# A change to a kernel

A Trainium2 kernel in raw Bass. Each change is traced through the code before it is run; then its result is given, and at the end why.

## The inputs

From the reference program:

~~~python
kernel_name = 'mk_adaln_attn_ffn_d1_seqx_r8_79da38'
~~~

The reference program's inputs, by name, type and shape:

~~~text
x: float32 [8, 128, 512]
itok_Bx16_0_63: int32 [8, 16]
itok_B_207_1644: int32 [8]
itok_B_1_14: int32 [8]
L0_cond_Wq: float32 [4096, 512]
L0_cond_Wk: float32 [1024, 512]
L0_cond_Wv: float32 [1024, 512]
L0_cond_Wo: float32 [512, 4096]
L0_cond_q_norm_w: float32 [128]
L0_cond_k_norm_w: float32 [128]
L0_cond_k_cache: float32 [64, 32, 8, 128]
L0_cond_v_cache: float32 [64, 32, 8, 128]
L0_attn_w_gate: float32 [1376, 512]
L0_attn_w_up: float32 [1376, 512]
L0_attn_w_down: float32 [512, 1376]
L0_cond2_weight: float32 [16, 512, 512]
L0_ffn_packed_w: int32 [131072]
L0_ffn_packed_b: int32 [256]
L0_ffn_scale_w: float32 []
L0_ffn_scale_b: float32 []
~~~

## The kernel

This version passes the check below. Parts that the changes do not touch are left out, as marked.

~~~python
import math
from contextlib import ExitStack
import concourse.bass as bass
from concourse import mybir
F32 = mybir.dt.float32
F32R = mybir.dt.float32r
BF16 = mybir.dt.bfloat16
I32 = mybir.dt.int32
U32 = mybir.dt.uint32
U16 = mybir.dt.uint16
ALU = mybir.AluOpType
ACT = mybir.ActivationFunctionType
P = 128
B, S, DM = 8, 128, 512
D, HQ, HK = 128, 32, 8
REP = HQ // HK
PAGES, PSIZE, NPP = 64, 32, 16
L = NPP * PSIZE
KEYS = L + S
HALF = KEYS // 2
NK = DM // P
NC = L // P
NJ = KEYS // P
GQ = REP * D
GW = GQ + 2 * D
STEPS = HK * B
EPS = 1e-6
SOFTMAX_SCALE = float(D) ** -0.5
NEG = -1e30
# ... lines 30 to 34 left out
TWO_PI = (6.28125, 0.0019350051879882812, 3.0199157663446503e-07)
PI = 3.141592653589793
Q_CALLS = 3
W_PIECES = [(slice(0, 2), slice(0, GQ)), (slice(2, NK), slice(0, GQ)), (slice(0, NK), slice(GQ, GW))]
WO_HALVES = [slice(0, REP // 2), slice(REP // 2, REP)]
# ... lines 40 to 46 left out
STEP_SIZES = (650.0, 900.0, 1200.0)
AIM = 7.5
WU_ON_DVE = (2, 3)
WG_AT = {STEPS - 7: 0, STEPS - 6: 3, STEPS - 5: 1, STEPS - 4: 2}
ALL_ADDED = STEPS
# ... lines 52 to 58 stand in the diff
C_ID, C_INV, C_PART, C_LANE, C_RANK = 0, 128, 192, 193, 194
C_KEY = C_RANK + TOP
C_ALL = C_KEY + L
def live(s):
    return 0 <= s < STEPS
def wait(eng, sem, n):
    if n > 0:
        eng.wait_ge(sem, n)
# ... lines 67 to 70 left out
def product3(pe, out, left, right, start, stop):
    pe.matmul(out, left[0], right[0], start=start, stop=False)
    pe.matmul(out, left[0], right[1], start=False, stop=False)
    return pe.matmul(out, left[1], right[0], start=False, stop=stop)
def adaln_attn_ffn(nc, xt, xn, lens, pages, ids, wqkv, wo, qw, kw, kc, vc, wg, wu, wd, wa, pw, pb, scales,
                   consts, out):
    with ExitStack() as whole:
        def semaphore(name):
            return whole.enter_context(nc.semaphore(name))
        def tensors(stack):
            return lambda name, shape, dt=F32: stack.enter_context(nc.sbuf_tensor(name, shape, dt))
        sb = tensors(whole)
        acc = sb("acc", [P, B, DM])
        cst = sb("cst", [P, C_KEY])
        ident = cst[:, C_ID:C_ID + P]
        const_in = semaphore("const_in")
        pages_in = semaphore("pages_in")
        table_in = semaphore("table_in")
        key_in = semaphore("key_in")
# ... lines 90 to 92 left out
        wo_in = semaphore("wo_in")
# ... lines 94 to 99 left out
        wo_hi_done = semaphore("wo_hi_done")
        wo_lo_done = [semaphore(f"wo_lo_done{n}") for n in range(2)]
        setup_dve = semaphore("setup_dve")
# ... lines 103 to 108 stand in the diff
        q_chunks = semaphore("q_chunks")
        kv_projected = semaphore("kv_projected")
        q_copied = semaphore("q_copied")
        kv_copied = semaphore("kv_copied")
# ... lines 113 to 129 left out
        max_done = [semaphore(f"max_done{h}") for h in range(REP)]
# ... lines 131 to 147 left out
        with ExitStack() as phase1:
            sb = tensors(phase1)
            ps = lambda name, n: phase1.enter_context(nc.psum_tensor(name, [P, n], F32))
            proj_ps = ps("proj_ps", 512)
# ... lines 152 to 157 stand in the diff
            xt_hi = sb("xt_hi", [P, B, NK, S], F32R)
            xt_at = aligned(nc.sbuf_base)
            xt_lo = sb("xt_lo", [P, B, NK, S], F32R)
# ... lines 161 to 163 left out
            mask = sb("mask", [P, B, KEYS], BF16)
            rest_at = aligned(nc.sbuf_base)
            assert rest_at == weights_at + 4 * NK * FI * 4
            qa = sb("qa", [P, B, D])
            qb = sb("qb", [P, B, D])
            ka = sb("ka", [P, B, D])
            kb = sb("kb", [P, B, D])
            kg = sb("kg", [P, 2, NC, D])
            rot_q = sb("rot_q", [P, 2, REP, D])
            qk = sb("qk", [P, REP + 1, D])
# ... lines 174 to 180 left out
            probs = sb("probs", [P, 2, REP, KEYS])
            vg = sb("vg", [P, 2, NC, D])
            vn = sb("vn", [P, 4, D])
            v_hi = sb("v_hi", [P, 2, NJ, D], F32R)
            v_lo = sb("v_lo", [P, 2, NJ, D], F32R)
            wo_hi = sb("wo_hi", [P, REP, DM], F32R)
# ... lines 187 to 197 left out
            row_max = sb("row_max", [P, REP])
# ... lines 199 to 205 left out
            lens_f = sb("lens_f", [P, B])
            phase1_end = aligned(nc.sbuf_base)
            by_batch = lambda k: acc[:, k, :].rearrange("p (b f) -> p b f", b=B)
            angle, turns, sines, cosines = (by_batch(k) for k in (0, 1, 5, 6))
# ... lines 210 to 215 stand in the diff
        wd_in = semaphore("wd_in")
        wa_in = semaphore("wa_in")
# ... lines 218 to 261 left out
        with ExitStack() as phase2:
            sb = tensors(phase2)
            ps = lambda name, n: phase2.enter_context(nc.psum_tensor(name, [P, n], F32))
# ... lines 265 to 295 left out
            bias = place("bias", [DM])
# ... lines 297 to 318 left out
            HT_JOBS = [FCH[0:4], FCH[4:8], FCH[8:]]
# ... lines 320 to 348 left out
            with nc.Block() as block:
                @block.sync
                def _(sp):
# ... lines 352 to 410 left out
                def _(pool):
# ... lines 412 to 422 left out
                    def gather_k(s, b, g, chunks=range(NC)):
                        if b == 0 and g > 0:
                            hold([(place, s // 2 * (NC * 16)) for place in k_in + v_in])
                            pool.tensor_scalar(idx[:, :], idx[:, :], 1.0, None, ALU.add).then_inc(idx_ready, 1)
                        if chunks[0] == 0:
                            hold([(idx_ready, g + 1), (kc_turned, s if s >= FIRST else s - 1)])
                        for c in chunks:
                            pool.indirect_dma_start(
                                kg[:, b % 2, c, :], None, kc,
                                bass.IndirectOffsetOnAxis(ap=idx[:, b * NC + c:b * NC + c + 1], axis=0))\
                                .then_inc(k_in[b % 2], 16)
                    def gather_v(s, b, chunks=range(NC)):
                        if chunks[0] == 0:
                            hold([(v_lo_done, s - 1)])
                        for c in chunks:
                            pool.indirect_dma_start(
                                vg[:, b % 2, c, :], None, vc,
                                bass.IndirectOffsetOnAxis(ap=idx[:, b * NC + c:b * NC + c + 1], axis=0))\
                                .then_inc(v_in[b % 2], 16)
                    def split_v(s, b):
                        wait(pool, v_hi_done, s + 1)
                        pool.tensor_tensor(v_lo[:, b % 2, 0:NC, :], vg[:, b % 2, :, :],
                                           v_hi[:, b % 2, 0:NC, :].bitcast(F32), ALU.subtract)
                        pool.tensor_tensor(v_lo[:, b % 2, NC, :], vn[:, b % 4, :],
                                           v_hi[:, b % 2, NC, :].bitcast(F32), ALU.subtract).then_inc(v_lo_done, 1)
                    def norms(s, b):
                        wait(pool, squares_done, s + 1)
                        pool.tensor_tensor(ss_eps[:, :], ss[:, :], eps[:, :], ALU.add).then_inc(eps_added, 1)
                        wait(pool, eps_added, s + 1)
                        wait(pool, exp_done[REP - 1], s - 1)
                        pool.tensor_tensor(rstd[:, b % 2, :], ss_eps[:, :], power[:, :], ALU.pow)\
                            .then_inc(rstd_done, 1)
                    def step(s, b, g):
# ... lines 456 to 470 left out
                    def add_x(i):
# ... lines 472 to 477 left out
                        pool.tensor_tensor(x1s[t][:, :], x1s[t][:, :], xns[t][:, :], ALU.add).then_inc(x1_done, 1)
                    def add_bias(i):
                        t = own(i)
                        wait(pool, x1_done, i + 1)
                        pool.tensor_tensor(xns[t][:, :], x1s[t][:, :], bias[:, :], ALU.add).then_inc(x1b_done, 1)
# ... lines 483 to 487 left out
                    def add_int4(i):
# ... lines 489 to 491 left out
                        pool.tensor_tensor(acc[:, i, :], ys[t][:, :], xns[t][:, :], ALU.add).then_inc(res_done, 1)
# ... lines 493 to 500 left out
                    def add_bias_last():
                        wait(pool, x1_last_done, len(HALVES))
                        pool.tensor_tensor(xns[1][:, :], x1s[1][:, :], bias[:, :], ALU.add).then_inc(x1b_done, 1)
                    def last_tile(i):
                        y_lo(i - 2)
                        add_int4(i - 2)
                        add_x(i - 1)
                        add_bias(i - 1)
# ... lines 509 to 529 stand in the diff
                                    split_up(pool, k)
                    pool.drain()
                    front(2)
# ... lines 533 to 537 left out
                def _(pe):
                    def pair(hi, lo, at):
                        return hi[at], lo[at]
                    def project_q(s, b, g, ks):
# ... lines 542 to 548 stand in the diff
                        for k in ks:
                            last = product3(pe, proj_ps[:, :], (xt_hi[:, b, k, :], xt_lo[:, b, k, :]),
                                            (w_hi[:, k, 0:GQ], w_lo[:, k, 0:GQ]), k == 0, k == NK - 1)
                        last.then_inc(q_chunks, 1)
                    def project_kv(s, b, g, ks):
# ... lines 554 to 562 stand in the diff
                    def turn_cached_k(s, b):
                        wait(pe, p_lo_done[3], s - 1)
                        wait(pe, k_in[b % 2], (s // 2 + 1) * (NC * 16))
                        for c in range(NC):
                            last = pe.transpose(turn_ps[0][:, c * P:(c + 1) * P], kg[:, b % 2, c, :], ident)
                        last.then_inc(kc_turned, 1)
                    def turn_q(s, b):
                        wait(pe, p_lo_done[4], s - 1)
                        wait(pe, ropeq_done, s + 1)
                        for h in range(REP):
                            last = pe.transpose(turn_ps[1][:, h * P:(h + 1) * P], rot_q[:, b % 2, h, :], ident)
                        last.then_inc(q_turned, 1)
                    def turn_new_k(s):
                        wait(pe, kc_lo_done, s + 1)
                        wait(pe, ropek_done, s + 1)
                        pe.transpose(turn_ps[0][:, 0:P], rot_k[:, :], ident).then_inc(kn_turned, 1)
                    def scores(s, heads):
# ... lines 580 to 582 left out
                        for h in heads:
                            wait(pe, max_done[(h + 2) % REP], s if h < 2 else s + 1)
# ... lines 585 to 590 left out
                    def turn_probs(s, b, j):
# ... lines 592 to 598 left out
                        for h in range(REP):
                            last = pe.transpose(turn_ps[1 - j % 2][:, h * P:(h + 1) * P],
                                                probs[:, b % 2, h, j * P:(j + 1) * P], ident)
                        last.then_inc(p_turned[j], 1)
# ... lines 603 to 608 stand in the diff
                                        (pt_hi[:, at, :], pt_lo[:, at, :]), j == 0, j == NJ - 1)
                        if j == NJ - 1:
                            last.then_inc(valued, 1)
                    def project_o(s, b, g):
                        wait(pe, kv_copied, at_most(s + 4))
# ... lines 614 to 628 left out
                    def step(s, b, g):
# ... lines 630 to 737 left out
                    def turn_h(i, n):
# ... lines 739 to 749 left out
                        to = h_ps(i, n)
# ... lines 751 to 871 left out
                    def last_tile(i):
# ... lines 873 to 894 left out
                        turn_y_last(0)
                        int4(i - 1)
# ... lines 897 to 905 stand in the diff
                        late_step(s, s % B, s // B)
                    second_tile(1)
# ... lines 908 to 911 left out
                def _(act):
                    def split_w(g, n):
                        ks, cols = W_PIECES[n]
                        if g == 0:
                            act.wait_ge(w0_in[n], 16)
                        else:
                            wait(act, w_in, g * 16)
                        if n < 2:
                            wait(act, q_chunks, g * (B * Q_CALLS) - (0 if n else Q_CALLS - 1))
                        else:
                            wait(act, kv_projected, g * B)
                        act.activation(w_hi[:, ks, cols], w_raw[:, ks, cols], ACT.Copy).then_inc(w_hi_done[n], 1)
                    def split_wo(g):
# ... lines 925 to 936 stand in the diff
                        wait(act, squares_done, s)
                        act.activation(qk[:, 0:REP, :].rearrange("p h d -> p (h d)"), proj_ps[:, :], ACT.Copy)\
                            .then_inc(q_copied, 1)
# ... lines 940 to 947 stand in the diff
                        act.activation(v_hi[:, b % 2, 0:NC, :], vg[:, b % 2, :, :], ACT.Copy)
                        act.activation(v_hi[:, b % 2, NC, :], vn[:, b % 4, :], ACT.Copy).then_inc(v_hi_done, 1)
                    def squares(s):
                        wait(act, eps_added, s)
                        wait(act, q_copied, s + 1)
                        wait(act, kv_copied, s + 1)
                        for h in range(REP + 1):
                            last = act.activation(squared[:, h, :], qk[:, h, :], ACT.Square, accum_out=ss[:, h:h + 1])
                        last.then_inc(squares_done, 1)
                    def split_cached_k(s):
                        wait(act, kc_turned, s + 1)
                        act.activation(kt_hi[:, 0:L], turn_ps[0][:, :], ACT.Copy).then_inc(kc_hi_done, 1)
                    def split_q(s):
                        wait(act, q_turned, s + 1)
                        act.activation(qt_hi[:, :], turn_ps[1][:, :], ACT.Copy).then_inc(q_hi_done, 1)
                    def split_new_k(s):
                        wait(act, kn_turned, s + 1)
                        act.activation(kt_hi[:, L:KEYS], turn_ps[0][:, 0:P], ACT.Copy).then_inc(kn_hi_done, 1)
                    def exps(s, b, heads):
                        if heads[0] == 0:
                            wait(act, recip_done, s)
                        for h in heads:
                            wait(act, shift_done[h], s + 1)
                            row = probs[:, b % 2, h, :]
                            act.activation(row, row, ACT.Exp, bias=shift[:, h:h + 1],
                                           scale=rstd[:, b % 2, h:h + 1], accum_out=sums[:, h:h + 1])\
                                .then_inc(exp_done[h], 1)
                    def split_probs(s, b, j):
                        wait(act, p_turned[j], s + 1)
                        act.activation(pt_hi[:, (b + j) % 2, :], turn_ps[1 - j % 2][:, :], ACT.Copy)\
                            .then_inc(p_hi_done[j], 1)
                    def split_o(s):
                        wait(act, valued, s + 1)
                        act.activation(ot_hi[:, :], value_ps[:, :], ACT.Copy).then_inc(o_hi_done, 1)
                    def step(s, b, g):
# ... lines 983 to 990 left out
                        if live(s):
                            split_probs(s, b, 2)
                        if live(s + 1):
                            exps(s + 1, b1, (3,))
                        if s == TAIL + 1:
# ... lines 996 to 1002 stand in the diff
                        if s == TAIL + 1:
                            split_up(2)
                        if live(s):
                            split_probs(s, b, 4)
                        if s == TAIL + 1:
                            split_up(3)
                        if live(s + 3):
# ... lines 1010 to 1023 stand in the diff
                            split_o(s)
                        if live(s + 2):
                            split_new_k(s + 2)
# ... lines 1027 to 1034 left out
                        if next_w:
                            split_w(g + 1, 1)
                        if live(s + 1):
# ... lines 1038 to 1047 stand in the diff
                            split_w(g + 1, 2)
                        if live(s + 2):
                            exps(s + 2, b2, (0,))
# ... lines 1051 to 1056 left out
                    def split_gate(s):
                        k = WG_AT.get(s)
                        if k is not None:
                            act.wait_ge(wg_in[k // 2], 16)
                            act.wait_ge(kv_projected, WG_FREE[k])
                            act.activation(wg_hi[:, k, :], wg_raw[:, k, :], ACT.Copy).then_inc(wg_hi_done, 1)
                    def split_up(k):
                        act.wait_ge(wu_in, 16)
                        if k > 1:
                            act.wait_ge(max_done[REP - 1], STEPS)
                        act.activation(wu_hi[:, k, :], wu_raw[:, k, :], ACT.Copy).then_inc(wu_hi_done, 1)
# ... lines 1068 to 1073 stand in the diff
                        act.activation(c_sb[:, :], front_ps[i][:, :], ACT.Copy).then_inc(ct_copied, 1)
                        wait(act, ct_copied, i + 1)
                        act.activation(ct_hi[i % 2][:, :], c_sb[:, :], ACT.Copy).then_inc(ct_hi_done, 1)
# ... lines 1077 to 1084 left out
                    def copy_h(i, n):
                        t = own(i)
                        job, c, to = HT_JOBS[n], 4 * n, h_ps(i, n)
# ... lines 1088 to 1097 left out
                    def copy_down(i):
# ... lines 1099 to 1102 left out
                        act.activation(x1s[t][:, :], out_pss[t], ACT.Copy).then_inc(down_copied, 1)
                    def copy_x1(i):
# ... lines 1105 to 1107 left out
                        act.activation(x1s[t][:, :], turn_pss[t], ACT.Copy).then_inc(x1_copied, 1)
                    def copy_y(i):
# ... lines 1110 to 1113 left out
                        act.activation(ys[t][:, :], out_pss[t], ACT.Copy).then_inc(y_copied, 1)
                    def split_y(i):
                        t = own(i)
                        wait(act, y_turned, i + 1)
                        act.activation(ys[t][:, :], turn_pss[t], ACT.Copy).then_inc(yt_copied, 1)
                        wait(act, yt_copied, i + 1)
                        act.activation(yt_his[t][:, :], ys[t][:, :], ACT.Copy).then_inc(yt_hi_done, 1)
                    def scale_int4(i):
                        t = own(i)
                        wait(act, int4_done, i + 1)
                        act.activation(ys[t][:, :], out_pss[t], ACT.Copy, scale=scl[:, 0:1]).then_inc(int4_scaled, 1)
# ... lines 1125 to 1137 left out
                    def copy_y_last(half):
                        wait(act, adapted, B + half)
                        at = HALVES[half]
                        act.activation(ys[1][:, at], adapted_last_ps[half], ACT.Copy).then_inc(y_copied, 1)
                    def round_y_last(half):
                        wait(act, y_turned, B + half)
                        at = HALVES[half]
                        act.activation(yt_his[1][:, at], turn_last_ps[half], ACT.Copy).then_inc(yt_hi_done, 1)
                    def last_tile(i):
# ... lines 1147 to 1158 left out
                        round_y_last(0)
                        scale_int4(i - 1)
# ... lines 1161 to 1174 stand in the diff
                    act.wait_ge(scales_in, 2 * 16)
                    for i in range(1, B - 1):
# ... lines 1177 to 1179 left out
                def _(dve):
                    links = [0]
                    def link(instruction):
                        links[0] += 1
                        instruction.then_inc(setup_dve, 1)
                        dve.wait_ge(setup_dve, links[0])
                    def split_w(g, n):
                        ks, cols = W_PIECES[n]
                        wait(dve, w_hi_done[n], g + 1)
                        dve.tensor_tensor(w_lo[:, ks, cols], w_raw[:, ks, cols], w_hi[:, ks, cols].bitcast(F32),
                                          ALU.subtract).then_inc(w_lo_done[n], 1)
                    def split_wo(g, n):
                        hs = WO_HALVES[n]
                        wait(dve, wo_hi_done, g + 1)
                        dve.tensor_tensor(wo_lo[:, hs, :], wo_raw[:, hs, :], wo_hi[:, hs, :].bitcast(F32), ALU.subtract)\
                            .then_inc(wo_lo_done[n], 1)
                    def over_heads(table):
                        return table.unsqueeze(1).broadcast_to((P, REP, table.shape[-1]))
# ... lines 1198 to 1204 stand in the diff
                        q = qk[:, 0:REP, :]
                        dve.tensor_tensor(rot_q[:, b % 2, :, :], q, over_heads(qa[:, b, :]), ALU.mult)
                        dve.tensor_tensor(rot_b[:, 0:REP, lo], q[:, :, hi], over_heads(qb[:, b, lo]), ALU.mult)
                        dve.tensor_tensor(rot_b[:, 0:REP, hi], q[:, :, lo], over_heads(qb[:, b, hi]), ALU.mult)\
                            .then_inc(ropeq_parts, 1)
                    def add_q(s, b):
                        wait(dve, ropeq_parts, s + 1)
                        dve.tensor_tensor(rot_q[:, b % 2, :, :], rot_q[:, b % 2, :, :], rot_b[:, 0:REP, :], ALU.add)\
# ... lines 1213 to 1219 stand in the diff
                        k, norm = qk[:, REP, :], rstd[:, b % 2, REP:REP + 1]
                        dve.scalar_tensor_tensor(rot_k[:, :], k, norm, ka[:, b, :], ALU.mult, ALU.mult)
                        dve.scalar_tensor_tensor(rot_b[:, REP, lo], k[:, hi], norm, kb[:, b, lo], ALU.mult, ALU.mult)
                        dve.scalar_tensor_tensor(rot_b[:, REP, hi], k[:, lo], norm, kb[:, b, hi], ALU.mult, ALU.mult)\
# ... lines 1224 to 1227 left out
                    def split_cached_k(s):
                        wait(dve, kc_hi_done, s + 1)
                        dve.tensor_tensor(kt_lo[:, 0:L], turn_ps[0][:, :], kt_hi[:, 0:L].bitcast(F32), ALU.subtract)\
                            .then_inc(kc_lo_done, 1)
                    def split_q(s):
                        wait(dve, q_hi_done, s + 1)
                        dve.tensor_tensor(qt_lo[:, :], turn_ps[1][:, :], qt_hi[:, :].bitcast(F32), ALU.subtract)\
                            .then_inc(q_lo_done, 1)
                    def split_new_k(s):
                        wait(dve, kn_hi_done, s + 1)
                        dve.tensor_tensor(kt_lo[:, L:KEYS], turn_ps[0][:, 0:P], kt_hi[:, L:KEYS].bitcast(F32),
                                          ALU.subtract).then_inc(kn_lo_done, 1)
                    def maxima(s, b, heads):
                        def bias(h):
                            wait(dve, max_done[h], s + 1)
# ... lines 1243 to 1245 left out
                        for h in heads:
                            if h == 0:
                                if s < B:
                                    dve.wait_ge(mask_done, s + 1)
                                    dve.wait_ge(setup_pool, SETUP_POOL)
                                wait(dve, p_turned[NJ - 1], s - 1)
                            wait(dve, scored[h], s + 1)
                            dve.tensor_tensor_reduce(
# ... lines 1254 to 1260 stand in the diff
                            bias(h)
                    def normalise(s, b, heads):
                        if heads[0] == 0:
                            wait(dve, exp_done[REP - 1], s + 1)
                            dve.reciprocal(recips[:, :], sums[:, :]).then_inc(recip_done, 1)
                            wait(dve, recip_done, s + 1)
                        for h in heads:
                            row = probs[:, b % 2, h, :]
                            last = dve.tensor_scalar(row, row, recips[:, h:h + 1], None, ALU.mult)
                        if h == REP - 1:
                            last.then_inc(probs_done, 1)
                    def split_probs(s, b, j):
                        wait(dve, p_hi_done[j], s + 1)
                        at = (b + j) % 2
                        dve.tensor_tensor(pt_lo[:, at, :], turn_ps[1 - j % 2][:, :], pt_hi[:, at, :].bitcast(F32),
                                          ALU.subtract).then_inc(p_lo_done[j], 1)
# ... lines 1277 to 1287 left out
                    def tables(n, group):
                        bs = TABLE_GROUPS[group]
                        if group == 0:
                            dve.wait_ge(table_in, 2 * 16)
                            dve.wait_ge(sines_done, 1)
                        ta, tb, factor = ((qa, qb, 1.0), (ka, kb, float(D) ** 0.5))[n]
                        w_of = lambda half: qkw[:, n, half].unsqueeze(1).broadcast_to((P, bs.stop - bs.start, D // 2))
                        dve.scalar_tensor_tensor(ta[:, bs, lo], cosines[:, bs, :], factor, w_of(lo), ALU.mult, ALU.mult)
                        dve.scalar_tensor_tensor(ta[:, bs, hi], cosines[:, bs, :], factor, w_of(hi), ALU.mult, ALU.mult)
                        dve.scalar_tensor_tensor(tb[:, bs, lo], sines[:, bs, :], -factor, w_of(hi), ALU.mult, ALU.mult)
                        dve.scalar_tensor_tensor(tb[:, bs, hi], sines[:, bs, :], factor, w_of(lo), ALU.mult, ALU.mult)\
                            .then_inc(tables_done[n], 1)
                    def split_x(b):
# ... lines 1301 to 1343 stand in the diff
                        split_probs(s, b, 2)
                        rotate_k(s + 2, b2)
                        normalise(s + 1, b1, (0,))
                        split_probs(s, b, 3)
# ... lines 1348 to 1486 left out
                    def pick_guess(i, guess):
                        m, step = m_sb[i % 2], STEP_SIZES[guess]
# ... lines 1489 to 1532 left out
                    def drop_lower_half(i):
# ... lines 1534 to 1545 left out
                        with dve.Else():
# ... lines 1547 to 1575 left out
                            dve.tensor_tensor(h[:, :], kept, su[:, :], ALU.mult).then_inc(h_done, 1)
# ... lines 1577 to 1586 left out
                    def split_y_last(half):
                        at = HALVES[half]
                        wait(dve, yt_hi_done, B + half)
                        dve.tensor_tensor(yt_los[1][:, at], turn_last_ps[half], yt_his[1][:, at].bitcast(F32),
                                          ALU.subtract).then_inc(yt_lo_last_done, 1)
                    def finish_last():
                        wait(dve, int4_done, B)
                        wait(dve, x1b_done, B)
                        dve.scalar_tensor_tensor(acc[:, B - 1, :], out_pss[1], scl[:, 0:1], xns[1][:, :],
                                                 ALU.mult, ALU.add).then_inc(res_last_done, 1)
                    def unpack(parity):
# ... lines 1598 to 1605 left out
                        unpack_link(dve.tensor_scalar(wf[:, :, parity, :], wf_i[:, :, parity, :], -8.0, None, ALU.add))
                    def unpack_bias():
                        dve.wait_ge(scales_in, 2 * 16)
# ... lines 1609 to 1635 stand in the diff
                        if b == 0:
                            step_with_wo(s, g)
                        elif b == B - 4 and g + 1 < HK:
# ... lines 1639 to 1706 left out
~~~

## The check

Each version is built for the chip and then run in the instruction-level simulator with its race detector on. The run must end, and the outputs must be finite and agree with the reference within bounds. A version can fail by a data race, a semaphore race, a deadlock, NaN or inf, wrong values, a read of memory that it has not written, or a refusal by the build. The simulator fills memory that was never written with NaN and refuses most reads of bytes that still belong to an earlier tile.

## Change 1, to the kernel above

~~~diff
--- before.py
+++ after.py
@@ -52,7 +52,9 @@
 TAIL = STEPS - 3
 WG_FREE = {0: STEPS - 4, 3: STEPS - 4, 1: STEPS - 1, 2: STEPS}
 FIRST = 3
-SINES_READY = 11
+SINES_READY = 12
+FILLED = 6
+HIDE = 2.0 ** 100
 SETUP_POOL = 3
 TABLE_GROUPS = [slice(0, FIRST), slice(FIRST, 2 * FIRST), slice(2 * FIRST, B)]
 PI_IN = 3.1415925
@@ -103,6 +105,8 @@
         setup_pool = semaphore("setup_pool")
         sines_done = semaphore("sines_done")
         tables_done = [semaphore(f"tables_done{n}") for n in range(2)]
+        pool_tables_done = [semaphore(f"pool_tables_done{n}") for n in range(2)]
+        filled = semaphore("filled")
         mask_done = semaphore("mask_done")
         held = semaphore("held")
         idx_ready = semaphore("idx_ready")
@@ -152,6 +156,8 @@
             turn_ps = [ps("turn_ps0", 512), ps("turn_ps1", 512)]
             score_ps = [ps("score_ps0", 1024), ps("score_ps1", 1024)]
             value_ps = ps("value_ps", 512)
+            def kv_ps(s):
+                return value_ps if s < FIRST else proj_ps
             weights_at = aligned(nc.sbuf_base)
             w_raw = sb("w_raw", [P, NK, GW])
             wo_raw = sb("wo_raw", [P, REP, DM])
@@ -210,6 +216,7 @@
             trig = acc[:, 5:7, :]
             qkw = acc[:, 4, 0:2 * D].rearrange("p (n d) -> p n d", n=2)
             key_no = acc[:, 7, :]
+            hide_from = acc[:, 4, 2 * D:2 * D + B]
         packed_in = semaphore("packed_in")
         scales_in = semaphore("scales_in")
         wu_in = semaphore("wu_in")
@@ -509,21 +516,34 @@
                         y_lo(i - 1)
                         add_bias_last()
                         add_int4(i - 1)
+                    def tables(n, group):
+                        bs, lo, hi = TABLE_GROUPS[group], slice(0, D // 2), slice(D // 2, D)
+                        pool.wait_ge(table_in, 2 * 16)
+                        pool.wait_ge(sines_done, 1)
+                        ta, tb, factor = ((qa, qb, 1.0), (ka, kb, float(D) ** 0.5))[n]
+                        w_of = lambda half: qkw[:, n, half].unsqueeze(1).broadcast_to((P, bs.stop - bs.start, D // 2))
+                        pool.scalar_tensor_tensor(ta[:, bs, lo], cosines[:, bs, :], factor, w_of(lo), ALU.mult, ALU.mult)
+                        pool.scalar_tensor_tensor(ta[:, bs, hi], cosines[:, bs, :], factor, w_of(hi), ALU.mult, ALU.mult)
+                        pool.scalar_tensor_tensor(tb[:, bs, lo], sines[:, bs, :], -factor, w_of(hi), ALU.mult, ALU.mult)
+                        pool.scalar_tensor_tensor(tb[:, bs, hi], sines[:, bs, :], factor, w_of(lo), ALU.mult, ALU.mult)\
+                            .then_inc(pool_tables_done[n], 1)
                     pool.wait_ge(setup_pool, SETUP_POOL)
                     ahead, behind = range(0, NC // 2), range(NC // 2, NC)
                     gather_k(0, 0, 0)
                     gather_k(1, 1, 0)
-                    gather_v(0, 0, ahead)
                     norms(0, 0)
-                    gather_v(0, 0, behind)
+                    gather_v(0, 0)
+                    norms(1, 1)
+                    gather_k(2, 2, 0)
                     gather_v(1, 1, ahead)
-                    norms(1, 1)
+                    split_v(0, 0)
+                    norms(2, 2)
                     gather_v(1, 1, behind)
-                    gather_k(2, 2, 0)
-                    norms(2, 2)
-                    split_v(0, 0)
+                    tables(1, 1)
                     for s in range(STEPS):
                         step(s, s % B, s // B)
+                        if s in (0, 1):
+                            tables(s, 2)
                         if s == STEPS - 3:
                             for k in range(NK):
                                 if k not in WU_ON_DVE:
@@ -542,7 +562,10 @@
                         if b == 0 and ks[0] in (0, 2):
                             wait(pe, w_lo_done[ks[0] // 2], g + 1)
                         if ks[0] == 0:
-                            wait(pe, kv_copied, s)
+                            if s > FIRST:
+                                wait(pe, kv_copied, s)
+                            else:
+                                wait(pe, q_copied, s)
                             wait(pe, acc_added, s - 3)
                             if s < B:
                                 wait(pe, xt_lo_done, s + 1)
@@ -554,9 +577,12 @@
                         if ks[0] == 0:
                             if b == 0:
                                 wait(pe, w_lo_done[2], g + 1)
-                            wait(pe, q_copied, s + 1)
+                            if s < FIRST:
+                                wait(pe, kv_copied, s)
+                            else:
+                                wait(pe, q_copied, s + 1)
                         for k in ks:
-                            last = product3(pe, proj_ps[:, 0:2 * D], (xt_hi[:, b, k, :], xt_lo[:, b, k, :]),
+                            last = product3(pe, kv_ps(s)[:, 0:2 * D], (xt_hi[:, b, k, :], xt_lo[:, b, k, :]),
                                             (w_hi[:, k, GQ:GW], w_lo[:, k, GQ:GW]), k == 0, k == NK - 1)
                         if ks[-1] == NK - 1:
                             last.then_inc(kv_projected, 1)
@@ -603,6 +629,8 @@
                     def values(s, b, j):
                         if j == 0:
                             wait(pe, v_lo_done, s + 1)
+                            if s == 0:
+                                wait(pe, kv_copied, FIRST)
                         wait(pe, p_lo_done[j], s + 1)
                         at = (b + j) % 2
                         last = product3(pe, value_ps[:, :], (v_hi[:, b % 2, j, :], v_lo[:, b % 2, j, :]),
@@ -897,9 +925,33 @@
                         turn_y_last(1)
                         int4_last(0)
                         int4_last(1)
-                    pe.wait_ge(const_in, 2 * 16)
-                    for s in range(-3, 0):
-                        step(s, s % B, -1)
+                    def steps_ahead():
+                        pe.wait_ge(filled, 1)
+                        for _ in range(FILLED):
+                            pe.matmul(value_ps[:, :], probs[:, 0, 0, 0:P], probs[:, 0, 0, 0:DM], start=True, stop=True)
+                        pe.wait_ge(const_in, 2 * 16)
+                        for ks in ((0, 1), (2,), (3,)):
+                            project_q(0, 0, 0, ks)
+                        project_kv(0, 0, 0, range(NK))
+                        for ks in ((0, 1), (2,), (3,)):
+                            project_q(1, 1, 0, ks)
+                        turn_cached_k(0, 0)
+                        turn_q(0, 0)
+                        project_kv(1, 1, 0, range(NK))
+                        project_q(2, 2, 0, (0, 1))
+                        turn_new_k(0)
+                        project_q(2, 2, 0, (2,))
+                        project_q(2, 2, 0, (3,))
+                        scores(0, (0, 1))
+                        project_kv(2, 2, 0, range(NK))
+                        scores(0, (2, 3))
+                        turn_cached_k(1, 1)
+                        turn_q(1, 1)
+                        turn_new_k(1)
+                        scores(1, (0, 1))
+                        turn_probs(0, 0, 0)
+                        scores(1, (2, 3))
+                    steps_ahead()
                     for s in range(TAIL + 1):
                         step(s, s % B, s // B)
                     for s in range(TAIL + 1, STEPS):
@@ -925,12 +977,6 @@
                         wait(act, wo_in, (g + 1) * 16)
                         wait(act, o_projected, g * B)
                         act.activation(wo_hi[:, :, :], wo_raw[:, :, :], ACT.Copy).then_inc(wo_hi_done, 1)
-                    def split_first_wo(n):
-                        hs = WO_HALVES[n]
-                        act.wait_ge(wo_in, 16)
-                        half = act.activation(wo_hi[:, hs, :], wo_raw[:, hs, :], ACT.Copy)
-                        if n:
-                            half.then_inc(wo_hi_done, 1)
                     def copy_q(s):
                         wait(act, q_chunks, (s + 1) * Q_CALLS)
                         wait(act, ropeq_done, s)
@@ -940,8 +986,8 @@
                     def copy_kv(s, b):
                         wait(act, kv_projected, s + 1)
                         wait(act, ropek_done, s)
-                        act.activation(qk[:, REP, :], proj_ps[:, 0:D], ACT.Copy)
-                        act.activation(vn[:, b % 4, :], proj_ps[:, D:2 * D], ACT.Copy).then_inc(kv_copied, 1)
+                        act.activation(qk[:, REP, :], kv_ps(s)[:, 0:D], ACT.Copy)
+                        act.activation(vn[:, b % 4, :], kv_ps(s)[:, D:2 * D], ACT.Copy).then_inc(kv_copied, 1)
                     def split_v(s, b):
                         wait(act, v_in[b % 2], (s // 2 + 1) * (NC * 16))
                         wait(act, kv_copied, s + 1)
@@ -996,7 +1042,7 @@
                             act.activation(warm[:, :], cst[:, C_PART:C_PART + 1], ACT.Silu)
                         if next_w:
                             split_w(g + 1, 0)
-                        if b == 0 and s > 0:
+                        if b == 0:
                             split_wo(g)
                         if live(s):
                             split_probs(s, b, 3)
@@ -1010,14 +1056,8 @@
                             copy_q(s + 3)
                         if s == TAIL:
                             front(0)
-                        if s == -3:
-                            split_first_wo(0)
                         if live(s + 2):
                             split_cached_k(s + 2)
-                        if s == -2:
-                            split_first_wo(1)
-                        if s == -1:
-                            split_x(4)
                         if live(s + 2):
                             split_q(s + 2)
                         if live(s):
@@ -1038,10 +1078,11 @@
                             split_probs(s + 1, b1, 0)
                         if live(s + 3):
                             squares(s + 3)
-                        if s == -3:
-                            split_x(FIRST)
-                        if 0 <= s < B - 5:
+                        if s < B - 5:
                             split_x(s + 5)
+                            hide_keys(s + 4)
+                        if s == B - 5:
+                            hide_keys(B - 1)
                         if live(s + 1):
                             split_v(s + 1, b1)
                         if next_w:
@@ -1068,6 +1109,46 @@
                     def split_x(b):
                         act.wait_ge(x_in[0 if b == 0 else 1 if b < FIRST else 2], 16)
                         act.activation(xt_hi[:, b, :, :], x_raw[:, b, :, :], ACT.Copy).then_inc(xt_hi_done, 1)
+                    def hide_keys(b):
+                        act.wait_ge(key_in, 16)
+                        act.activation(mask[:, b, 0:L], key_no, ACT.Relu, bias=hide_from[:, b:b + 1], scale=HIDE)\
+                            .then_inc(mask_done, 1)
+                    def steps_ahead():
+                        split_x(0)
+                        for n in range(len(W_PIECES)):
+                            split_w(0, n)
+                        split_x(1)
+                        act.wait_ge(setup_dve, SINES_READY)
+                        act.activation(trig, trig, ACT.Sin).then_inc(sines_done, 1)
+                        copy_q(0)
+                        split_x(2)
+                        copy_kv(0, 0)
+                        squares(0)
+                        copy_q(1)
+                        split_cached_k(0)
+                        split_q(0)
+                        hide_keys(0)
+                        split_new_k(0)
+                        copy_kv(1, 1)
+                        squares(1)
+                        split_x(3)
+                        hide_keys(1)
+                        exps(0, 0, (0,))
+                        copy_q(2)
+                        split_cached_k(1)
+                        exps(0, 0, (1,))
+                        split_q(1)
+                        exps(0, 0, (2,))
+                        split_new_k(1)
+                        exps(0, 0, (3,))
+                        copy_kv(2, 2)
+                        split_v(0, 0)
+                        squares(2)
+                        split_probs(0, 0, 0)
+                        exps(1, 1, (0,))
+                        hide_keys(2)
+                        split_x(4)
+                        hide_keys(3)
                     def front(i):
                         wait(act, c_turned, i + 1)
                         wait(act, ct_lo_done, i)
@@ -1161,14 +1242,8 @@
                         round_y_last(1)
                     act.wait_ge(setup_pool, 2)
                     act.activation(warm[:, :], eps[:, 0:1], ACT.Sin)
-                    split_x(0)
-                    for n in range(len(W_PIECES)):
-                        split_w(0, n)
-                    act.wait_ge(setup_dve, SINES_READY)
-                    act.activation(trig, trig, ACT.Sin).then_inc(sines_done, 1)
-                    for b in range(1, FIRST):
-                        split_x(b)
-                    for s in range(-3, STEPS):
+                    steps_ahead()
+                    for s in range(STEPS):
                         step(s, s % B, s // B)
                     silu(1)
                     magnitudes(1)
@@ -1198,7 +1273,10 @@
                     lo, hi = slice(0, D // 2), slice(D // 2, D)
                     def rotate_q(s, b):
                         if s < B:
-                            dve.wait_ge(tables_done[0], s // FIRST + 1)
+                            if s < 2 * FIRST:
+                                dve.wait_ge(tables_done[0], s // FIRST + 1)
+                            else:
+                                dve.wait_ge(pool_tables_done[0], 1)
                         wait(dve, q_copied, s + 1)
                         wait(dve, ropeq_done, s)
                         wait(dve, q_turned, s - 1)
@@ -1213,7 +1291,10 @@
                             .then_inc(ropeq_done, 1)
                     def rotate_k(s, b):
                         if s < B:
-                            dve.wait_ge(tables_done[1], s // FIRST + 1)
+                            if s < FIRST:
+                                dve.wait_ge(tables_done[1], 1)
+                            else:
+                                dve.wait_ge(pool_tables_done[1], s // FIRST)
                         wait(dve, kn_turned, s)
                         wait(dve, kv_copied, s + 1)
                         wait(dve, rstd_done, s + 1)
@@ -1254,7 +1335,7 @@
                                 probs[:, b % 2, h, :].rearrange("p (a k) -> p a k", a=2),
                                 score_ps[h % 2][:, :].rearrange("p (a k) -> p a k", a=2)[:, :, 0:HALF],
                                 mask[:, b, :].rearrange("p (a k) -> p a k", a=2),
-                                1.0, -3e38, ALU.add, ALU.max, row_max[:, h:h + 1]).then_inc(max_done[h], 1)
+                                1.0, -3e38, ALU.subtract, ALU.max, row_max[:, h:h + 1]).then_inc(max_done[h], 1)
                             if h:
                                 bias(h - 1)
                         if h == REP - 1:
@@ -1301,43 +1382,34 @@
                         dve.wait_ge(xt_hi_done, b + 1)
                         dve.tensor_tensor(xt_lo[:, b, :, :], x_raw[:, b, :, :], xt_hi[:, b, :, :].bitcast(F32),
                                           ALU.subtract).then_inc(xt_lo_done, 1)
-                    def hide_keys(b):
-                        dve.wait_ge(key_in, 16)
-                        dve.tensor_scalar(mask[:, b, 0:L], key_no, lens_f[:, b:b + 1], NEG, ALU.is_ge, ALU.mult)\
-                            .then_inc(mask_done, 1)
                     def steps_ahead():
                         rotate_q(0, 0)
                         add_q(0, 0)
                         tables(1, 0)
                         split_x(2)
-                        for b in range(B - 2):
-                            hide_keys(b)
-                        rotate_k(0, 0)
                         split_cached_k(0)
                         split_q(0)
+                        rotate_k(0, 0)
                         split_new_k(0)
                         rotate_q(1, 1)
+                        maxima(0, 0, (0, 1))
                         add_q(1, 1)
-                        maxima(0, 0, range(REP))
-                        split_x(3)
+                        maxima(0, 0, (2, 3))
+                        split_cached_k(1)
                         rotate_k(1, 1)
-                        tables(0, 1)
-                        split_cached_k(1)
-                        normalise(0, 0, range(REP))
                         split_q(1)
                         split_new_k(1)
-                        tables(1, 1)
+                        split_x(3)
+                        normalise(0, 0, range(REP))
+                        maxima(1, 1, (0, 1))
                         split_probs(0, 0, 0)
                         rotate_q(2, 2)
+                        maxima(1, 1, (2, 3))
                         add_q(2, 2)
-                        maxima(1, 1, range(REP))
+                        tables(0, 1)
                     def setup_left(s):
                         if s < B - 4:
                             split_x(s + 4)
-                        if s in (1, 2):
-                            hide_keys(s + B - 3)
-                        if s in (2, 3):
-                            tables(s - 2, 2)
                     def step(s, b):
                         b1, b2, b3 = (b + 1) % B, (b + 2) % B, (b + 3) % B
                         split_probs(s, b, 1)
@@ -1609,27 +1681,29 @@
                         unpack_link(dve.tensor_scalar(bias[:, :], bias_i[:, :, :].rearrange("p n t -> p (n t)"), -8.0,
                                                       scl[:, 1:2], ALU.add, ALU.mult))
                         assert unpack_links[0] == UNPACKED
+                    dve.memset(probs[:, 0, 0, 0:DM], 0.0).then_inc(filled, 1)
                     dve.wait_ge(const_in, 2 * 16)
                     link(dve.tensor_copy(lens_f[:, :], lens_i[:, :]))
+                    link(dve.tensor_scalar(hide_from, lens_f[:, :], -HIDE, HIDE, ALU.mult, ALU.add))
                     link(dve.tensor_scalar(pos[:, :], lens_f[:, :], cst[:, C_PART:C_PART + 1], None, ALU.add))
                     shape = (P, B, D // 2)
                     link(dve.tensor_tensor(angle, pos[:, :].unsqueeze(2).broadcast_to(shape),
                                            cst[:, C_INV:C_INV + D // 2].unsqueeze(1).broadcast_to(shape), ALU.mult))
                     link(dve.tensor_scalar(turns, angle, 1 / (2 * PI), ROUND, ALU.mult, ALU.add))
                     link(dve.tensor_scalar(turns, turns, ROUND, None, ALU.subtract))
+                    link(dve.scalar_tensor_tensor(sines, turns, -TWO_PI[0], angle, ALU.mult, ALU.add))
                     split_x(0)
-                    link(dve.scalar_tensor_tensor(sines, turns, -TWO_PI[0], angle, ALU.mult, ALU.add))
                     link(dve.scalar_tensor_tensor(sines, turns, -TWO_PI[1], sines, ALU.mult, ALU.add))
+                    link(dve.scalar_tensor_tensor(sines, turns, -TWO_PI[2], sines, ALU.mult, ALU.add))
+                    link(dve.tensor_scalar(sines, sines, PI_IN, -PI_IN, ALU.min, ALU.max))
                     split_w(0, 0)
                     split_w(0, 1)
-                    link(dve.scalar_tensor_tensor(sines, turns, -TWO_PI[2], sines, ALU.mult, ALU.add))
-                    link(dve.tensor_scalar(sines, sines, PI_IN, -PI_IN, ALU.min, ALU.max))
                     link(dve.scalar_tensor_tensor(cosines, sines, -1.0, sines, ALU.mult, ALU.min))
                     link(dve.tensor_scalar(cosines, cosines, 0.5 * PI, None, ALU.add))
                     assert links[0] == SINES_READY
                     split_w(0, 2)
+                    split_x(1)
                     tables(0, 0)
-                    split_x(1)
                     steps_ahead()
                     for s in range(TAIL + 1):
                         b, g = s % B, s // B
~~~

### Trace

1. The hunks in order.
- Constants: SINES_READY goes from 11 to 12; FILLED and HIDE are new.
- Semaphores: pool_tables_done[0..1] and filled.
- kv_ps(s): value_ps for s<3, else proj_ps.
- hide_from: acc[:,4,256:264].
- Pool: a tables() function, a reordered prologue, and tables(s,2) after steps 0 and 1.
- PE: new waits in project_q and project_kv, kv_ps as the target, a kv_copied wait in values(0), and a handwritten steps_ahead with six filler matmuls into value_ps.
- ACT: split_first_wo is dropped, copy_kv reads kv_ps, split_wo(0) moves into step 0, hide_keys moves here, and steps_ahead is new.
- DVE: new waits in rotate_q and rotate_k, ALU.subtract in maxima, hide_keys dropped, prologue reordered, memset of probs, and one more link.

2. Link count. The links are lens_f, hide_from, pos, angle, turns, turns, sines×3, clamp, cosines×2, which makes 12. `assert links[0] == SINES_READY` holds. ACT waits for 12 before Sin and before every hide_keys, so hide_from and lens_f are written by then.

3. Mask arithmetic. hide_from = HIDE·(1−len), and ACT gives Relu(HIDE·key + HIDE·(1−len)). At key=len−1 this is 0, and at key=len it is 2^100. The largest value is near 2^109, finite in bf16 and fp32. The old form hid keys with `is_ge`, the same set. `ALU.subtract` with scores as first operand gives score−mask, hugely negative, and exp gives 0. The Trainium skill ("ScalarE: Activation LUTs") gives func(scale·in+bias) as one fused multiply-add, with relu in every table set; bias is a [P,1] SBUF operand. Values are legal.

4. Is mask[:,b,L:KEYS] of the right sign under subtraction? Its writer is in left-out Pool set-up, guarded by `dve.wait_ge(setup_pool, SETUP_POOL)`. Zeros are indifferent to the sign; a NEG entry would not be. Those lines are left out, so this stays a residual risk. No printed line writes NEG there.

5. mask_done counts. ACT does hide 0..3 ahead, then s=0,1,2 gives 4,5,6, and s=3 gives 7: eight increments in order. maxima(s) waits s+1. maxima(0) needs 1, issued before split_new_k(0); maxima(1) needs 2, before exps(0,(0,)). In the loop, hide(s+4) in ACT step s leads maxima by two steps. hide_keys(7) reads acc[:,4] and acc[:,7] in ACT step 3. Batch 4's output needs split_o(4), later on the same FIFO engine, so an overwrite of acc[:,4] by its sum follows the read.

6. Tables. DVE makes (0,0), (1,0), (0,1); Pool makes (1,1), then (0,2) and (1,2). rotate_q(3..5) wants tables_done[0]≥2, satisfied by (0,1). rotate_q(6,7) wants pool_tables_done[0]≥1, satisfied after Pool step 0. rotate_k(3) wants 3//3=1 and rotate_k(6) wants 2; Pool increments [1] exactly twice. Pool waits for sines_done and table_in. The slices of ka and qa are disjoint by group. All operands are SBUF, which Pool can reach. Could acc[:,4..6] be overwritten while Pool reads? rotate_k(6), early in DVE step 4, waits for pool_tables_done[1]≥2, and batch 4's sum depends on that step's later probability blocks. The adder's lines are left out, but split_o(4) needs those blocks. The Trainium skill does not say that Pool lacks scalar_tensor_tensor; that legality is a small remaining risk.

7. PSUM use. proj_ps: q(1) waits q_copied 1, q(2) waits 2, q(3) waits 3, kv(3) waits q_copied 4, q(4) waits kv_copied 4. Each covers the last reader, for q(4) together with `wait(pe, acc_added, s - 3)`, which covers the read of batch 0's output sum. value_ps: the fillers and kv(0) are PE in order; kv(1) waits kv_copied 1, kv(2) waits 2, and values(0,0,0) waits kv_copied 3. Under the bank rule in the Trainium skill ("PSUM — Partial Sum Buffer"), no PE write meets an ACT read here. Each group starts with start=True and none is interleaved in the same bank.

8. Filler. The memset covers probs[:,0,0,0:512] of 640 columns; PE waits for filled. DVE's next write of that row is maxima(0), which waits for scored[0], issued by PE after the fillers. Both matmul operands are fp32 and the output is 512 fp32, one bank.

9. Prologue cycle check, first half. PE q(0) and kv(0) need w_lo and xt_lo, from DVE split_w and split_x(0), which need only ACT's head. DVE's 12 links wait on nothing from PE. q(1) needs q_copied 1 and xt_lo 2, both ahead of ACT or DVE blocks. turn_q(0) needs add_q(0). kv(1) needs copy_kv(0). q(2) needs copy_q(1) (q_chunks 6, ropeq 1, squares 1) and DVE split_x(2). turn_new_k(0) needs DVE split_cached_k(0) and rotate_k(0), whose rstd comes from norms(0) after squares(0). ACT split_new_k(0) follows. All close.

10. Second half. scores(0,(0,1)) feed maxima(0,(0,1)); add_q(1) then releases copy_q(2). kv(2) waits kv_copied 2, from ACT copy_kv(1), before exps. scores(0,(2,3)) wait for max_done[0] and [1] at 1. turn_cached_k(1) and turn_q(1) follow, then ACT split_cached_k(1) and split_q(1), with exps(0,1) served by bias(1) at h=2. turn_new_k(1) needs DVE split_cached_k(1) and rotate_k(1), and rstd 2 from norms(1). scores(1,(0,1)) need split_new_k(1); turn_probs(0,0,0) needs normalise(0), after exps(0,(3,)). DVE maxima(1,(0,1)) precede its split_probs(0,0,0), and PE scores precede turn_probs likewise. exps(1,(0,)) need recip_done 1 and the second shift. No cycle.

11. Pool order. norms(1) needs squares_done 2; ACT squares(1) needs eps_added 1, already given. gather_k(2) holds for kc_turned 1. split_v(0,0) needs v_hi_done 1, ACT's split_v after copy_kv(2), before squares(2); norms(2) follows it and needs squares_done 3. squares(2) needs eps_added 2, from norms(1), earlier. v_in[0] gets 4·16=64 from the whole gather_v(0,0). No loop.

12. Coverage. ACT now enters step 0 with q, kv and squares through 2, cached/new k and q through 1, exps(0,all), exps(1,0), split_v(0), split_probs(0,0) and x through 4, which is what steps −3..−1 gave. DVE has x through 3, and step s adds s+4. split_wo(0) in ACT step 0 waits for wo_in 16 and o_projected 0; it increments wo_hi_done once, as g=1 does at step 8. `step_with_wo(s, g)` serves both in the same position, so step 0 inherits that order.

13. Weighing. No fault follows from the printed lines. Riskiest new access: values(0) over value_ps after copy_kv(2), closed by `wait(pe, kv_copied, FIRST)`. What remains is the unseen mask tail's sign and Pool's acceptance of the new instruction. The forecast is a pass.

Verdict before the run: it passes the check (chance of passing: 80 in 100).

### Result

The version was refused by the build.

~~~text
ValueError: I-437: Engine Pool is invalid for TensorScalarPtr instruction. Must be DVE. A scalar_tensor_tensor runs only on the Vector engine (DVE), and the compiler refuses the program. Use nc.vector.scalar_tensor_tensor
  line 1778, in kernel: adaln_attn_ffn(nc, *args, out)
  line 417, in adaln_attn_ffn: @block.gpsimd
  line 542, in _: tables(1, 1)
  line 525, in tables: pool.scalar_tensor_tensor(ta[:, bs, lo], cosines[:, bs, :], factor, w_of(lo), ALU.mult, ALU.mult)
~~~

## Trying a fix

Step 6 of the trace named this risk: it left Pool's acceptance of `scalar_tensor_tensor` open. I-437 confirms it: Pool is invalid for TensorScalarPtr at line 525, the first product in the new Pool `tables`, reached from `tables(1, 1)` at line 542. A repair can keep Pool's tables but build them from `tensor_scalar` and `tensor_tensor`.

~~~diff
--- before.py
+++ after.py
@@ -107,4 +107,5 @@
         tables_done = [semaphore(f"tables_done{n}") for n in range(2)]
         pool_tables_done = [semaphore(f"pool_tables_done{n}") for n in range(2)]
+        pool_tables_scaled = semaphore("pool_tables_scaled")
         filled = semaphore("filled")
         mask_done = semaphore("mask_done")
@@ -517,4 +518,5 @@
                         add_bias_last()
                         add_int4(i - 1)
+                    scaled = [0]
                     def tables(n, group):
                         bs, lo, hi = TABLE_GROUPS[group], slice(0, D // 2), slice(D // 2, D)
@@ -523,8 +525,15 @@
                         ta, tb, factor = ((qa, qb, 1.0), (ka, kb, float(D) ** 0.5))[n]
                         w_of = lambda half: qkw[:, n, half].unsqueeze(1).broadcast_to((P, bs.stop - bs.start, D // 2))
-                        pool.scalar_tensor_tensor(ta[:, bs, lo], cosines[:, bs, :], factor, w_of(lo), ALU.mult, ALU.mult)
-                        pool.scalar_tensor_tensor(ta[:, bs, hi], cosines[:, bs, :], factor, w_of(hi), ALU.mult, ALU.mult)
-                        pool.scalar_tensor_tensor(tb[:, bs, lo], sines[:, bs, :], -factor, w_of(hi), ALU.mult, ALU.mult)
-                        pool.scalar_tensor_tensor(tb[:, bs, hi], sines[:, bs, :], factor, w_of(lo), ALU.mult, ALU.mult)\
+                        pool.tensor_scalar(ta[:, bs, lo], cosines[:, bs, :], factor, None, ALU.mult)
+                        pool.tensor_scalar(ta[:, bs, hi], cosines[:, bs, :], factor, None, ALU.mult)
+                        pool.tensor_scalar(tb[:, bs, lo], sines[:, bs, :], -factor, None, ALU.mult)
+                        pool.tensor_scalar(tb[:, bs, hi], sines[:, bs, :], factor, None, ALU.mult)\
+                            .then_inc(pool_tables_scaled, 1)
+                        scaled[0] += 1
+                        pool.wait_ge(pool_tables_scaled, scaled[0])
+                        pool.tensor_tensor(ta[:, bs, lo], ta[:, bs, lo], w_of(lo), ALU.mult)
+                        pool.tensor_tensor(ta[:, bs, hi], ta[:, bs, hi], w_of(hi), ALU.mult)
+                        pool.tensor_tensor(tb[:, bs, lo], tb[:, bs, lo], w_of(hi), ALU.mult)
+                        pool.tensor_tensor(tb[:, bs, hi], tb[:, bs, hi], w_of(lo), ALU.mult)\
                             .then_inc(pool_tables_done[n], 1)
                     pool.wait_ge(setup_pool, SETUP_POOL)
~~~

Pool already runs both replacement forms, and each table keeps its two multiplications in the same order. The new semaphore separates scaling from the in-place products; its counts are 1, 2 and 3 over the three calls. `pool_tables_done` still rises only after the last product, so the DVE waits keep their meaning. Risks are the extra semaphore, and what the refused build hid: the sign of the unseen mask tail and a race in the new prologue. Chance of passing: 77 in 100.

The patched version passed the check.

The pass confirms that Pool takes the split form and that the reordered prologue holds in the simulator; the patched version was not run on a chip. The patch cures the fault for the check. Pool keeps all three table calls, at the price of one more semaphore, a wait of Pool on itself in each call and eight compute instructions per call in place of four. No other printed Pool line needs mending.

## Why change 1 failed

The rule is the builder's, stated by the message: a `scalar_tensor_tensor` runs only on the Vector engine, wherever its operands lie. Before the change the printed tables were all made by the `dve.` form of `tables`, so the fused operation stayed on the engine that has it. No count, wait or buffer takes part in the refusal.

On a chip. The build refuses this version, so no program exists and nothing reaches a chip.

The trace in hindsight. Step 6 went wrong. It checked memory ("All operands are SBUF, which Pool can reach") and then let the opcode through, taking the lack of a known prohibition as near-permission. Step 13 repeated it as a leftover beside a forecast of a pass.

The printed code gave a warning, though no proof. Every printed `scalar_tensor_tensor` before the change is issued as `dve.`, while Pool's printed compute instructions are `tensor_tensor` and `tensor_scalar`. The added Pool `tables` was the DVE function copied with the engine name changed, its two waits made unconditional and its semaphore replaced by `pool_tables_done`.

The refused build tested none of the trace's conclusions on ordering, mask values and PSUM use. The patched version keeps those parts of the change and passed, so the unseen mask tail of step 4 brought no failure in the check.

To carry over. When a change moves a helper from the Vector engine to Pool, check each opcode for that engine as well as its operands' memory; `scalar_tensor_tensor` is DVE only, so it stays there, or its arithmetic is rebuilt on Pool from operations that Pool takes, here `tensor_scalar` and `tensor_tensor`.
